# A change to a kernel

A Trainium2 kernel in raw Bass. Each change is traced through the code before it is run; then its result is given, and at the end why.

## The inputs

From the reference program:

~~~python
kernel_name = 'mk_xattn_seq_d4_seqx_r8_3c2079'
~~~

The reference program's inputs, by name, type and shape:

~~~text
x: float32 [8, 128, 256]
ctx_2048: float32 [8, 128, 256]
mask_Bx1xSxS2_ff0: float32 [8, 1, 128, 128]
mask_1x1xSxS2_fc1: float32 [1, 1, 128, 128]
mask_Bx1xSxS2_ff1: float32 [8, 1, 128, 128]
L0_xattn_Wqkv0: float32 [3072, 128]
L0_xattn_Wqkv1: float32 [3072, 128]
L0_xattn_Winj0: float32 [3072, 128]
L0_xattn_Winj1: float32 [3072, 128]
L0_xattn_Wo: float32 [128, 1024]
L0_xattn_bo: float32 [128]
L0_xattn_r_w_bias: float32 [16, 64]
L1_xattn_Wq: float32 [256, 256]
L1_xattn_bq: float32 [256]
L1_xattn_Wk: float32 [256, 64]
L1_xattn_bk: float32 [64]
L1_xattn_Wv: float32 [256, 64]
L1_xattn_bv: float32 [64]
L1_xattn_Wo: float32 [256, 256]
L1_xattn_bo: float32 [256]
L1_xattn_gamma: float32 [256]
L1_xattn_beta: float32 [256]
L2_xattn_ln1_scale: float32 [256]
L2_xattn_ln1_offset: float32 [256]
L2_xattn_wq1: float32 [256, 2048]
L2_xattn_bq1: float32 [2048]
L2_xattn_wk1: float32 [256, 2048]
L2_xattn_bk1: float32 [2048]
L2_xattn_wv1: float32 [256, 2048]
L2_xattn_bv1: float32 [2048]
L2_xattn_wo1: float32 [2048, 256]
L2_xattn_bo1: float32 [256]
L2_xattn_bias_k1: float32 [1, 1, 16, 128]
L2_xattn_bias_v1: float32 [1, 1, 16, 128]
L2_xattn_ln2_scale: float32 [256]
L2_xattn_ln2_offset: float32 [256]
L2_xattn_wq2: float32 [256, 2048]
L2_xattn_bq2: float32 [2048]
L2_xattn_wk2: float32 [256, 2048]
L2_xattn_bk2: float32 [2048]
L2_xattn_wv2: float32 [256, 2048]
L2_xattn_bv2: float32 [2048]
L2_xattn_wo2: float32 [2048, 256]
L2_xattn_bo2: float32 [256]
L2_xattn_bias_k2: float32 [1, 1, 16, 128]
L2_xattn_bias_v2: float32 [1, 1, 16, 128]
L2_xattn_ln_mlp_scale: float32 [256]
L2_xattn_ln_mlp_offset: float32 [256]
L2_xattn_w_fc1: float32 [256, 1024]
L2_xattn_b_fc1: float32 [1024]
L2_xattn_w_fc2: float32 [1024, 256]
L2_xattn_b_fc2: float32 [256]
L3_xattn_ln1_s: float32 [256]
L3_xattn_ln1_b: float32 [256]
L3_xattn_w_qkv: float32 [256, 768]
L3_xattn_b_qkv: float32 [768]
L3_xattn_w_ao: float32 [256, 256]
L3_xattn_b_ao: float32 [256]
L3_xattn_ln2_s: float32 [256]
L3_xattn_ln2_b: float32 [256]
L3_xattn_w_q: float32 [256, 256]
L3_xattn_b_q: float32 [256]
L3_xattn_w_kv: float32 [256, 512]
L3_xattn_b_kv: float32 [512]
L3_xattn_w_co: float32 [256, 256]
L3_xattn_b_co: float32 [256]
L3_xattn_ln3_s: float32 [256]
L3_xattn_ln3_b: float32 [256]
L3_xattn_w1: float32 [256, 1024]
L3_xattn_b1: float32 [1024]
L3_xattn_w2: float32 [1024, 256]
L3_xattn_b2: float32 [256]
~~~

## The kernel

This version passes the check below. Parts that the changes do not touch are left out, as marked.

~~~python
from contextlib import ExitStack
import numpy as np
import concourse.bass as bass
from concourse import mybir
F32 = mybir.dt.float32
F32R = mybir.dt.float32r
ALU = mybir.AluOpType
ACT = mybir.ActivationFunctionType
AX = mybir.AxisListType
P = 128
B = 8
D = 256
# ... lines 13 to 18 left out
COLS = {}
# ... lines 20 to 28 left out
class Shared:
    def __init__(self, nc, ctx, ins):
# ... lines 31 to 48 left out
        self.sm = sb("masked_scores", [P, 4, 512])
# ... lines 50 to 71 left out
        self.amask = sb("additive_mask", [P, B, P])
# ... lines 73 to 92 left out
    def col(self, name):
        at, n = COLS[name]
        return self.cols[:, at:at + n]
# ... lines 96 to 108 left out
        self.sem, self.base = sem, base
def wait(e, count, value):
    if isinstance(count, Count):
        e.wait_ge(count.sem, count.base + value)
    else:
        e.wait_ge(count, value)
PAIRS = [(0, 0), (0, 1), (1, 0)]
PARTS = [(c, *pair) for c in range(KC) for pair in PAIRS]
class Layer0:
# ... lines 118 to 125 left out
    def __init__(self, g):
# ... lines 127 to 135 left out
        self.s_full = s("l0_s_banks_full")
# ... lines 137 to 153 left out
        self.nmax = s("l0_negmax_ready")
# ... lines 155 to 167 left out
        self.u = g.sm[:, :, :].rearrange("p c t -> p (c t)").rearrange("p (b l) -> p b l", b=B)
        flat = [[g.split[:, m, k, :, :].rearrange("p c t -> p (c t)") for k in range(2)] for m in range(2)]
        self.zu = [[a.rearrange("p (b l) -> p b l", b=B) for a in parts] for parts in flat]
        self.q, self.k = ([[parts[:, i, k, :].rearrange("p (b l) -> p b l", b=self.UNITS)
                            for k in range(2)] for i in range(2)] for parts in (g.q_parts, g.k_parts))
# ... lines 173 to 178 left out
        self.ws = [[a.rearrange("p (q m o) -> p q m o", q=2, m=4) for a in parts] for parts in self.flat_ws]
# ... lines 180 to 195 left out
    def at(array, p):
# ... lines 197 to 199 left out
    def load_inputs(self, e):
        g, ins = self.g, self.g.ins
        def sources(half):
            for dst, name, sem in ((self.z, "x_dbl", self.z_loaded), (self.u, "ctx_dbl", self.u_loaded)):
                bs = slice(self.UNITS * half, self.UNITS * (half + 1))
# ... lines 205 to 215 left out
        e.dma_start(g.rows[:, :, :].rearrange("p r n -> p (r n)"),
                    ins["rows"].broadcast_to([P, len(ROWS) * D])).then_inc(self.rest_loaded, 16)
# ... lines 218 to 226 left out
    def group(self, m):
        i, s = divmod(m, 4)
        bank = (self.bQ, self.g.pS[0], self.g.pS[1], self.bQ)[s] if i == 0 else self.bQ
        return i, s // 2, slice((s % 2) * P, (s % 2) * P + P), bank
    def value_bank(self, n):
        return (self.bV, self.g.pT, self.g.pC, self.bV)[n] if n < 4 else self.bV
    def pe(self, e):
        g = self.g
        def project_qk(m):
# ... lines 236 to 244 left out
            bs = slice(self.UNITS * (i // NPAIR), self.UNITS * (i // NPAIR + 1))
# ... lines 246 to 267 left out
        def scores(n):
# ... lines 269 to 273 left out
            for it in range(2):
                for j, (kq, kk) in enumerate(PAIRS):
                    for h in range(2):
                        rows = slice(64 * h, 64 * h + 64)
# ... lines 278 to 280 left out
            mm.then_inc(self.s_full, 1)
# ... lines 282 to 372 left out
    def act(self, e):
# ... lines 374 to 386 left out
        def high_qk(m):
# ... lines 388 to 390 left out
            if q == 0:
                a = e.activation(self.q[i % 2][0][:, :, ls], src, ACT.Identity, bias=self.rwb[i % 2])
# ... lines 393 to 395 left out
        def exps(n, h):
            e.wait_ge(self.nmax, 2 * n + h + 1)
            if n >= 4:
                e.wait_ge(self.t_full, 2 * (n - 4) + 2)
            for it in range(2):
                a = e.activation(self.E[:, n % 4, h, it, :], self.S[h][:, it, :], ACT.Exp,
                                 bias=self.st[:, 1, n % 4, h, it:it + 1],
# ... lines 403 to 441 left out
    def dve(self, e):
        g = self.g
        def maxes(n, h):
            e.wait_ge(self.s_full, n + 1)
            e.tensor_reduce(self.st[:, 1, n % 4, h, :], self.S[h], AX.X, ALU.max, negate=True)\
                .then_inc(self.nmax, 1)
# ... lines 448 to 469 left out
        def low_qk(m):
# ... lines 471 to 473 left out
            if q == 0:
                a = e.scalar_tensor_tensor(out=self.q[i % 2][1][:, :, ls], in0=src, scalar=self.rwb[i % 2],
                                           in1=self.q[i % 2][0][:, :, ls].bitcast(F32),
                                           op0=ALU.add, op1=ALU.subtract)
# ... lines 478 to 482 left out
        def add_sources(c):
# ... lines 484 to 489 left out
            e.scalar_tensor_tensor(out=xs, in0=g.acc[k][:, :], scalar=self.bo, in1=xs,
                                   op0=ALU.add, op1=ALU.add).then_inc(self.f_x, 2)
# ... lines 492 to 540 left out
    def pool(self, e):
        g = self.g
        def low_weights(i, k):
            if k == 0:
                e.wait_ge(self.w_hi, i + 1)
            ws = slice(4 * P * k, 4 * P * (k + 1))
# ... lines 547 to 555 left out
        def normalise(n, h):
            e.wait_ge(self.rec, 2 * n + h + 1)
            e.tensor_tensor(self.E[:, n % 4, h, :, :], self.E[:, n % 4, h, :, :],
                            self.st[:, 3, n % 4, h, :].unsqueeze(2).broadcast_to([P, 2, D]),
                            ALU.mult).then_inc(self.norm, 1)
        def rstd(k):
            two = slice(2 * k, 2 * k + 2)
            e.wait_ge(self.f_aggr, 4 * k + 4)
            e.tensor_scalar(self.ve[:, two, :], self.mv[:, two, :, 1], 1e-5, None, ALU.add)\
                .then_inc(self.f_veps, 1)
            e.wait_ge(self.f_veps, k + 1)
            e.tensor_tensor(self.rs[:, two, :], self.ve[:, two, :],
                            g.eps[:, 1:2].unsqueeze(2).broadcast_to([P, 2, KC]), ALU.pow)\
# ... lines 569 to 610 left out
def row_rstd(s, e, k):
    two = slice(2 * k, 2 * k + 2)
    wait(e, s.aggr, 2 * k + 2)
    e.tensor_scalar(s.ve[:, two], s.mv[:, two, 1], s.eps, None, ALU.add).then_inc(s.veps.sem, 1)
    wait(e, s.veps, k + 1)
    e.tensor_tensor(s.rs[:, two], s.ve[:, two], s.g.eps[:, 1:2].broadcast_to([P, 2]), ALU.pow)\
        .then_inc(s.rstd.sem, 1)
class Norm:
# ... lines 619 to 649 left out
    def evacuate(self, e, c, bank):
        wait(e, self.t_full, c + 1)
        scale, offset = self.cols
        for b in (2 * c, 2 * c + 1):
            for k in range(KC):
                a = e.activation(self.dst[:, k, b * P:b * P + P],
                                 bank[:, (2 * (b % 2) + k) * P:(2 * (b % 2) + k + 1) * P],
                                 ACT.Identity, scale=scale[:, k:k + 1], bias=offset[:, k:k + 1])
            a.then_inc(self.done.sem, 1)
        if self.split:
            for b in (2 * c, 2 * c + 1):
                wait(e, self.done, b + 1)
                ts = slice(b * P, b * P + P)
                e.activation(self.g.split[:, 1, 0, :, ts], self.dst[:, :, ts], ACT.Copy)\
                    .then_inc(self.hi.sem, 1)
    def low(self, e, c):
        for b in (2 * c, 2 * c + 1):
            wait(e, self.hi, b + 1)
            hi, lo = (self.g.split[:, 1, part, :, b * P:b * P + P] for part in range(2))
# ... lines 669 to 691 left out
        for sem, value in self.prev:
# ... lines 693 to 700 left out
class SplitContext:
# ... lines 702 to 707 left out
    def act(self, e):
        g = self.g
        for sem, value in self.free:
            wait(e, sem, value)
        for c in range(KC):
            for half in range(2):
                ts = slice(half * HALF, half * HALF + HALF)
                e.activation(g.split[:, 0, 0, c, ts], g.cT[:, c, ts], ACT.Copy).then_inc(self.hi, 1)
    def dve(self, e):
        g = self.g
        for c in range(KC):
            for half in range(2):
                ts = slice(half * HALF, half * HALF + HALF)
# ... lines 721 to 725 left out
class Project:
# ... lines 727 to 741 left out
    def sp(self, e):
        pass
    def project(self, e, which):
        n = 4 * which
        for half in range(2):
            if half == 1 and not (self.keys_ahead and which == 0):
                for sem, value in self.prev:
                    wait(e, sem, value)
            for m in range(2):
                if n >= 4:
                    wait(e, self.qk, n - 3)
                for c in range(KC):
                    mm = e.matmul(self.banks[n % 4][:, :], self.ws[which][:, c, m * P:m * P + P],
                                  self.srcs[which][:, c, half * HALF:half * HALF + HALF],
                                  start=c == 0, stop=c == KC - 1)
                mm.then_inc(self.full.sem, 1)
                n += 1
    def pe(self, e):
        for sem, value in self.half_prev + self.w_loaded:
            wait(e, sem, value)
        if not self.keys_ahead:
            self.project(e, 0)
        self.project(e, 1)
        width = self.wv.shape[2]
        for b in range(B):
            if b < 4:
                wait(e, self.qk, 5 + b)
            else:
                wait(e, self.vs, b - 3)
            for c in range(KC):
                mm = e.matmul(self.banks[b % 4][:, 0:width], self.kv_src[:, c, b * P:b * P + P],
                              self.wv[:, c, :], start=c == 0, stop=c == KC - 1)
            mm.then_inc(self.full.sem, 1)
    def evacuate(self, e, which):
        n, dst = 4 * which, (self.kT, self.qT)[which]
        for half in range(2):
            for m in range(2):
                wait(e, self.full, n + 1)
                ts = slice(half * HALF, half * HALF + HALF)
                if which == 0 and self.hd == 16:
                    for j in range(2):
                        i = e.activation(dst[:, m, j, ts], self.banks[n % 4][:, :], ACT.Identity,
                                         scale=self.g.head16[:, j:j + 1],
                                         bias=self.bs[0][:, 2 * m + j:2 * m + j + 1])
                else:
                    i = e.activation(dst[:, m, ts], self.banks[n % 4][:, :], ACT.Identity,
                                     bias=self.bs[which][:, m:m + 1])
                i.then_inc(self.qk.sem, 1)
                n += 1
    def act(self, e):
        if not self.keys_ahead:
            self.evacuate(e, 0)
        self.evacuate(e, 1)
    def dve(self, e):
        n = self.hd * self.groups
        wait(e, self.ones, 2)
        for b in range(B):
            wait(e, self.full, 8 + b + 1)
            e.tensor_tensor(self.vx[:, b, :, 0:self.hd],
                            self.banks[b % 4][:, 0:n].rearrange("p (g n) -> p g n", g=self.groups),
                            self.bv[:, 0:n].rearrange("p (g n) -> p g n", g=self.groups),
                            ALU.add).then_inc(self.vs.sem, 1)
    def pool(self, e):
        for sem, value in self.prev:
            wait(e, sem, value)
        flat = self.vx.rearrange("p b g n -> p (b g) n")
        e.memset(flat[:, :, self.hd:self.hd + 1], 1.0).then_inc(self.ones.sem, 1)
        wait(e, self.ones, 1)
        e.memset(flat[:, :, self.hd + 1:32], 0.0).then_inc(self.ones.sem, 1)
    def drained(self):
        return [(self.qk, 8), (self.vs, B), (self.ones, 2)]
class SmallHeads:
    def __init__(self, g, name, project, hd, scale, multiply, masks_ready, wo, bo, x_read, one_mask=False):
        self.g, self.hd, self.scale, self.multiply = g, hd, scale, multiply
        self.n1 = self.cross = None
        self.wo, self.bo, self.x_read, self.one_mask = wo, bo, x_read, one_mask
        self.q_ready = [(project.qk, 8), (project.vs, B), (project.ones, 2)]
        self.keys_ready = [(project.qk, 4)]
        self.masks_ready = masks_ready
        self.per_batch = 2 if hd == 8 else 1
        self.R = R = B * self.per_batch
        self.parts = 2 if multiply else 1
        H = self.parts
        (self.keys, self.s_full, self.scaled, self.masked, self.nmax, self.shifted, self.exp,
# ... lines 826 to 833 stand in the diff
        self.qT = project.qT
        self.kT = project.kT
        self.vx = project.vx
        self.km = g.km[:, :, :].rearrange("p n (j t) -> p n j t", j=4)
        self.sm = [g.sm[:, :, :].rearrange("p n t -> p (n t)")]
        self.sm += [g.E[:, 2 * i:2 * i + 2, :].rearrange("p n t -> p (n t)") for i in range(2)]
        self.PT = [g.PT[:, :, :].rearrange("p n t -> p (n t)"), g.hT[:, :, :].rearrange("p c t -> p (c t)")]
        self.oT = [g.cx_all[:, 512 * i:512 * (i + 1)] for i in range(2)]
        spare = g.bv[:, :, :] if multiply else g.amask[:, 0:4, :].rearrange("p b t -> p (b t)")
        self.cxT = spare if multiply else spare.rearrange("p (n t) -> p n t", n=2)
        self.nm = [g.st[:, 16 * i:16 * (i + 1)] for i in range(3)]
        self.rc = [g.st[:, 144 + 16 * i:160 + 16 * i] for i in range(2)]
        self.bS, self.bT, self.bC, self.bX = g.s4, g.t2, g.c1, g.x1
        self.last_use = None
    def sp(self, e):
        pass
    def unit(self, r):
        return divmod(r, self.per_batch)
    def last_of_batch(self, r):
        return 0 <= r < self.R and (r + 1) % self.per_batch == 0
    def heads(self, slot):
        return slot.rearrange("p (n t) -> p n t", t=P)
    def pool(self, e):
        g = self.g
        for sem, value in self.keys_ready:
            wait(e, sem, value)
        def mask_keys(r):
            b, m = self.unit(r)
            if r >= 3:
                wait(e, self.s_full, r - 2)
            e.tensor_tensor(self.km[:, r % 3], self.kT[:, m, b * P:b * P + P].unsqueeze(1)
# ... lines 865 to 878 stand in the diff
        if not self.multiply:
            mask_keys(0)
            mask_keys(1)
        wait(e, *self.x_read)
        for b in range(B):
            e.tensor_tensor(g.x[:, b, :], g.x[:, b, :], self.bo, ALU.add).then_inc(self.xb.sem, 1)
        for sem, value in self.masks_ready:
# ... lines 886 to 907 stand in the diff
            for c in range(2):
                self.cross.norms[0].rstd_of(e, c)
    def pe(self, e):
        g = self.g
        for sem, value in self.q_ready:
            wait(e, sem, value)
        def scores(r):
            b, m = self.unit(r)
            bs = slice(b * P, b * P + P)
            if r >= 1:
                wait(e, self.scaled, self.parts * r)
            if self.multiply:
                for m in range(2):
                    for c in range(4):
                        rows = slice(32 * c, 32 * c + 32)
                        mm = e.matmul(self.bS[:, c, m * D:m * D + D], self.qT[rows, m, bs],
                                      self.kT[rows, m, :, bs], start=True, stop=True)
            else:
                wait(e, self.keys, r + 1)
                for c in range(4):
                    rows = slice(32 * c, 32 * c + 32)
                    mm = e.matmul(self.bS[:, c, :], self.qT[rows, m, bs], self.km[rows, r % 3],
                                  start=True, stop=True)
            mm.then_inc(self.s_full.sem, 1)
        def transposes(r, half):
            wait(e, self.exp, 2 * r + half + 1)
            if half == 1:
                wait(e, self.pt0, r + 1)
            elif r >= 1:
                wait(e, self.pt1, r)
            for k in range(8):
                at = (8 * half + k) * P
                mm = e.transpose(self.bT[:, k // 4, (k % 4) * P:(k % 4) * P + P],
                                 self.sm[r % 3][:, at:at + P], g.ident)
            mm.then_inc(self.t_full.sem, 1)
        def context(r):
            b, m = self.unit(r)
            wait(e, self.pt0, r + 1)
            wait(e, self.pt1, r + 1)
            if r >= 1:
                wait(e, self.ot, r)
            PT = self.PT[r % 2]
            if self.multiply:
                for c in range(4):
                    for s in range(4):
                        head, at = 8 * (s // 2) + 2 * c + s % 2, (4 * c + s) * P
                        mm = e.matmul(self.bC[32 * s:32 * s + 32, c * P:c * P + P],
                                      self.vx[:, b, head, :], PT[:, at:at + P], start=True, stop=True)
            else:
                for c in range(4):
                    mm = e.matmul(self.bC[32 * c:32 * c + 32, :], self.vx[:, b, 4 * m + c, :],
                                  PT[:, 512 * c:512 * c + 512], start=True, stop=True)
            mm.then_inc(self.c_full.sem, 1)
        def claim(after):
            if self.last_use:
                wait(e, *self.last_use)
            self.last_use = after
        def back_transposes(r):
            wait(e, self.ot, r + 1)
            claim((self.ctx, r + 1))
            for k in range(4):
                mm = e.transpose(self.bX[:, k * P:k * P + P], self.oT[r % 2][:, k * P:k * P + P], g.ident)
            mm.then_inc(self.tb_full.sem, 1)
        def normalised_transposes(b):
            wait(e, self.ctx, self.per_batch * (b + 1))
            claim((self.cx, b + 1))
            for c in range(KC):
                mm = e.transpose(self.bX[:, c * P:c * P + P], g.v[:, b, c * P:c * P + P], g.ident)
            mm.then_inc(self.ct_full.sem, 1)
        def output(b):
            claim((self.x, b + 1))
            for c in range(KC):
                mm = e.matmul(self.bX[:, 0:D], self.cxT[:, b % 2, c * P:c * P + P], self.wo[:, c, :],
                              start=c == 0, stop=c == KC - 1)
            mm.then_inc(self.o_full.sem, 1)
        for t in range(self.R + 6):
            if 0 <= t - 4 < self.R:
                back_transposes(t - 4)
            if t < self.R:
                scores(t)
            if 0 <= t - 2 < self.R:
                transposes(t - 2, 0)
            if self.last_of_batch(t - 5):
                normalised_transposes(self.unit(t - 5)[0])
            if 0 <= t - 3 < self.R:
                context(t - 3)
            if self.last_of_batch(t - 5):
                output(self.unit(t - 5)[0])
            if 0 <= t - 2 < self.R:
                transposes(t - 2, 1)
            if self.cross and t >= self.R + 2:
                self.cross.pe_key(e, t - self.R - 2)
    def act(self, e):
        g = self.g
# ... lines 1002 to 1019 stand in the diff
                wait(e, self.c_full, r - 1)
            e.activation(self.PT[r % 2][:, 1024 * half:1024 * half + 1024],
                         self.bT[:, :, :].rearrange("p n t -> p (n t)"), ACT.Copy)\
                .then_inc((self.pt0, self.pt1)[half].sem, 1)
        def evacuate_c(r):
            wait(e, self.c_full, r + 1)
            if r >= 2:
                wait(e, self.tb_full, r - 1)
            e.activation(self.oT[r % 2], self.bC[:, :], ACT.Copy).then_inc(self.ot.sem, 1)
        def evacuate_ct(b):
            wait(e, self.ct_full, b + 1)
            if b >= 2:
                wait(e, self.o_full, b - 1)
            e.activation(self.cxT[:, b % 2, :], self.bX[:, 0:D], ACT.Copy).then_inc(self.cx.sem, 1)
        if self.cross:
            self.cross.act_first(e)
        for t in range(self.R + 6):
            if self.multiply:
                if 0 <= t - 4 < self.R:
                    evacuate_c(t - 4)
                if 0 <= t - 2 < self.R:
                    exps(t - 2, 0)
                    exps(t - 2, 1)
                if self.last_of_batch(t - 5):
                    evacuate_ct(self.unit(t - 5)[0])
                if 0 <= t - 2 < self.R:
                    evacuate_t(t - 2, 0)
            else:
                if 0 <= t - 2 < self.R:
                    exps(t - 2, 1)
                if self.last_of_batch(t - 5):
                    evacuate_ct(self.unit(t - 5)[0])
                if 0 <= t - 2 < self.R:
                    evacuate_t(t - 2, 0)
                if 0 <= t - 3 < self.R:
                    evacuate_c(t - 3)
                if 0 <= t - 1 < self.R:
                    exps(t - 1, 0)
                if 0 <= t - 2 < self.R:
                    evacuate_t(t - 2, 1)
            if self.cross and t >= self.R + 2:
                self.cross.act_key(e, t - self.R - 2)
    def dve(self, e):
        g, hd = self.g, self.hd
        for sem, value in self.masks_ready:
            wait(e, sem, value)
        def scale_and_mask(r, part=0):
            b = 0 if self.one_mask else self.unit(r)[0]
            n = 4 // self.parts
            if part == 0:
                wait(e, self.s_full, r + 1)
                if r >= 3:
                    wait(e, self.t_full, 2 * (r - 3) + 2)
            e.scalar_tensor_tensor(out=self.heads(self.sm[r % 3])[:, 4 * n * part:4 * n * (part + 1), :],
                                   in0=self.heads(self.bS[:, n * part:n * (part + 1), :]
                                                  .rearrange("p c t -> p (c t)")),
                                   scalar=self.scale,
                                   in1=g.mask[:, b, :].unsqueeze(1).broadcast_to([P, 4 * n, P]),
                                   op0=ALU.mult, op1=ALU.mult if self.multiply else ALU.add)\
                .then_inc(self.scaled.sem, 1)
# ... lines 1080 to 1086 stand in the diff
                            self.heads(self.sm[r % 3])[:, n * part:n * (part + 1), :], AX.X, ALU.max,
                            negate=True).then_inc(self.nmax.sem, 1)
        def evacuate_t(r):
            wait(e, self.t_full, 2 * r + 2)
            if r >= 2:
                wait(e, self.c_full, r - 1)
            e.tensor_copy(self.PT[r % 2][:, 1024:2048], self.bT[:, :, :].rearrange("p n t -> p (n t)"))\
                .then_inc(self.pt1.sem, 1)
        def normalise(r):
            b, m = self.unit(r)
            wait(e, self.tb_full, r + 1)
            bank = self.bX[:, :].rearrange("p (n k) -> p n k", k=32)
            e.reciprocal(self.rc[r % 2], bank[:, :, hd]).then_inc(self.rec.sem, 1)
            wait(e, self.rec, r + 1)
            e.tensor_tensor(g.v[:, b, 16 * hd * m:16 * hd * (m + 1)].rearrange("p (n d) -> p n d", d=hd),
                            bank[:, :, 0:hd], self.rc[r % 2].unsqueeze(2).broadcast_to([P, 16, hd]),
                            ALU.mult).then_inc(self.ctx.sem, 1)
        def add_x(b):
            wait(e, self.xb, b + 1)
            wait(e, self.o_full, b + 1)
            e.tensor_tensor(g.x[:, b, :], self.bX[:, 0:D], g.x[:, b, :], ALU.add).then_inc(self.x.sem, 1)
        for t in range(self.R + 6):
            if self.multiply:
                if 0 <= t - 3 < self.R:
                    evacuate_t(t - 3)
                if 0 <= t - 4 < self.R:
                    normalise(t - 4)
                if 0 <= t - 1 < self.R:
                    maxes(t - 1, 0)
                if t < self.R:
                    scale_and_mask(t, 0)
                if 0 <= t - 1 < self.R:
                    maxes(t - 1, 1)
                if t < self.R:
                    scale_and_mask(t, 1)
                if self.last_of_batch(t - 5):
                    add_x(self.unit(t - 5)[0])
            else:
                if 0 <= t - 4 < self.R:
                    normalise(t - 4)
                if t < self.R:
                    scale_and_mask(t)
                if self.last_of_batch(t - 5):
                    add_x(self.unit(t - 5)[0])
                if t < self.R:
                    maxes(t)
            if self.cross:
                first = self.cross.norms[0]
                for c in range(2):
                    if t == self.R:
                        self.n1.statistics(e, c)
                    if t == self.R + 1 + c:
                        self.n1.finish(e, c)
                        first.statistics(e, c)
                    if t == self.R + 3 + c:
                        first.normalise(e, c)
    def drained(self):
        return [(self.x, B)]
class NormRows:
    def __init__(self, g, name, x_ready, eps, gamma, beta):
        self.g, self.x_ready, self.eps, self.gamma, self.beta = g, x_ready, eps, gamma, beta
        (self.stats, self.aggr, self.veps, self.rstd, self.scaled, self.x) = g.counts(
            "norm_rows", stats_ready=B, mean_var_ready=B, var_eps_ready=GROUPS, rstd_ready=GROUPS,
            scaled_ready=B, x_ready=B)
        self.bn = g.st[:, 64:112].rearrange("p (b k) -> p b k", b=B)
        self.mv = g.st[:, 112:128].rearrange("p (b k) -> p b k", b=B)
        self.ve = g.st[:, 128:136]
        self.rs = g.st[:, 136:144]
    def statistics(self, e, c):
        g = self.g
        row_stats(self, e, c)
        for b in (2 * c, 2 * c + 1):
            wait(e, self.aggr, b + 1)
            e.scalar_tensor_tensor(out=g.x[:, b, :], in0=g.x[:, b, :], scalar=self.mv[:, b, 0:1],
                                   in1=self.gamma, op0=ALU.subtract, op1=ALU.mult)\
                .then_inc(self.scaled.sem, 1)
    def rstd_of(self, e, c):
        row_rstd(self, e, c)
    def finish(self, e, c):
        g = self.g
        wait(e, self.rstd, c + 1)
        for b in (2 * c, 2 * c + 1):
            wait(e, self.scaled, b + 1)
            e.scalar_tensor_tensor(out=g.x[:, b, :], in0=g.x[:, b, :], scalar=self.rs[:, b:b + 1],
                                   in1=self.beta, op0=ALU.mult, op1=ALU.add).then_inc(self.x.sem, 1)
class Mlp:
# ... lines 1173 to 1185 left out
        for sem, value in self.w_free:
# ... lines 1187 to 1189 left out
    def pool(self, e):
        wait(e, self.norm.h, B)
        for b in range(B):
            e.tensor_tensor(self.g.x[:, b, :], self.g.x[:, b, :], self.b2, ALU.add)\
# ... lines 1194 to 1197 left out
        for half in range(2):
# ... lines 1199 to 1221 left out
    def act(self, e):
        g = self.g
        for n in range(16):
            half, f = divmod(n, 8)
            wait(e, self.f_full, n + 1)
            e.activation(self.gT[half][:, f, :], self.bF[n % 4][:, :], self.func,
                         bias=self.b1[:, f:f + 1]).then_inc(self.gelu.sem, 1)
# ... lines 1229 to 1231 left out
    def dve(self, e):
        g = self.g
        for b in range(B):
            wait(e, self.xb, b + 1)
            wait(e, self.o_full, b + 1)
            e.tensor_tensor(g.x[:, b, :], self.bO[b % 2][:, 0:D], g.x[:, b, :], ALU.add)\
# ... lines 1238 to 1240 left out
class CrossLayers:
# ... lines 1242 to 1253 left out
    def __init__(self, g, a1, n1, split, bo, norms, w_free):
# ... lines 1255 to 1267 left out
        self.s_full, self.s_free = s("l2_s_bank_full"), s("l2_s_bank_free_by_act")
        self.nmax, self.rec = s("l2_negmax_ready"), s("l2_recip_ready")
# ... lines 1270 to 1283 left out
        self.w_qk = [[a.rearrange("p (q c n) -> p q c n", q=2, c=KC) for a in parts]
                     for parts in self.flat_qk]
        self.flat_v = [[g.wv_parts[:, i, k, :] for k in range(2)] for i in range(2)]
        self.w_v = [[a.rearrange("p (c n) -> p c n", c=KC) for a in parts] for parts in self.flat_v]
        self.flat_wo = [[g.wo_parts[:, i, k, :] for k in range(2)] for i in range(2)]
        self.wo = [[a.rearrange("p (h n) -> p h n", h=2) for a in parts] for parts in self.flat_wo]
# ... lines 1290 to 1295 left out
        self.qT = [a.rearrange("p (h t) -> p h t", h=2)
                   for a in (g.qT[:, :], g.sm[:, :, :].rearrange("p n t -> p (n t)"))]
# ... lines 1298 to 1316 left out
        i, half = self.block(n // 4)
# ... lines 1318 to 1332 left out
    def load_rows(self, e, i):
        rows = self.weights("bv", i)[i % NPAIR:i % NPAIR + 1]
        e.dma_start(self.g.bv[:, :, :].rearrange("p k n -> p (k n)"), rows.broadcast_to([P, 2 * D]))\
# ... lines 1336 to 1339 left out
        for sem, value in self.w_free:
# ... lines 1341 to 1365 left out
        i, half = self.block(k)
        which, h = divmod(j, 2)
# ... lines 1368 to 1391 left out
    def pe(self, e):
        g = self.g
        issued = {"t": 0, "v": 0}
        def project_v(n):
# ... lines 1396 to 1401 left out
            if n < 2:
                wait(e, self.a1.scaled, self.a1.R)
# ... lines 1404 to 1410 left out
        def scores(n):
# ... lines 1412 to 1422 left out
            mm.then_inc(self.s_full, 1)
# ... lines 1424 to 1485 left out
    def evacuate(self, e, m):
        k, j = m
        i, half = self.block(k)
        which, h = divmod(j, 2)
        e.wait_ge(self.qk_full, self.place[m] + 1)
        bank = self.group_bank(m)
        if which == 0:
            a = e.activation(self.kT[i % 2][:, h, 4 * half:4 * half + 4, 0:P],
                             bank[:, :].rearrange("p (b t) -> p b t", b=4),
                             ACT.Identity, bias=self.k_cols[:, i, h:h + 1])
        else:
            a = e.activation(self.qT[i % 2][:, h, half * HALF:half * HALF + HALF], bank[:, :],
                             ACT.Identity, bias=self.qb[:, i, h:h + 1], scale=self.SCALE)
# ... lines 1499 to 1503 left out
    def high_qk(self, e, i, k):
# ... lines 1505 to 1509 left out
        ws = slice(512 * k, 512 * (k + 1))
# ... lines 1511 to 1527 left out
    def act(self, e):
        g = self.g
        def exps(n):
            e.wait_ge(self.nmax, n + 1)
            if n >= 4:
                e.wait_ge(self.t_full, n - 3)
            for h in range(2):
                a = e.activation(self.E[:, n % 4, h, :], self.bS[:, h * (P + 1):(h + 1) * (P + 1)],
                                 ACT.Exp, bias=self.st[:, 1, n % 4, h:h + 1],
# ... lines 1537 to 1573 left out
    def dve(self, e):
        g = self.g
        def evacuate_v(n):
# ... lines 1577 to 1579 left out
            e.tensor_tensor(g.v[:, n % B, :], self.value_bank(n)[:, 0:D], self.bv[i % 2], ALU.add)\
                .then_inc(self.v_ready, 1)
        def maxes(n):
            e.wait_ge(self.s_full, n + 1)
            e.tensor_reduce(self.st[:, 1, n % 4, :], self.bS[:, 0:2 * (P + 1)]
                            .rearrange("p (h t) -> p h t", h=2), AX.X, ALU.max, negate=True)\
                .then_inc(self.nmax, 1)
        def normalise(n):
# ... lines 1588 to 1590 left out
            e.tensor_tensor(self.E[:, n % 4, :, 0:P], self.E[:, n % 4, :, 0:P],
                            self.st[:, 3, n % 4, :].unsqueeze(2).broadcast_to([P, 2, P]),
                            ALU.mult).then_inc(self.norm, 1)
        def evacuate_c(n):
# ... lines 1595 to 1600 left out
            bias = self.learnt_v[:, i, :]
            e.tensor_tensor(hi, src, bias.unsqueeze(2).broadcast_to([P, 2, P]), ALU.add)\
                .then_inc(self.c_hi, 1)
            e.wait_ge(self.c_hi, n + 1)
            for h in range(2):
                a = e.scalar_tensor_tensor(out=lo[:, h, :], in0=src[:, h, :], scalar=bias[:, h:h + 1],
                                           in1=hi[:, h, :].bitcast(F32), op0=ALU.add, op1=ALU.subtract)
            a.then_inc(self.ctx, 1)
        def add_x(layer, c):
            e.wait_ge(self.acc_done, self.ADD[layer][c] - 3)
            for b in (2 * c, 2 * c + 1):
                e.wait_ge(self.xb, B * layer + b + 1)
                e.tensor_tensor(g.x[:, b, :], g.acc[c][:, (b % 2) * D:(b % 2) * D + D], g.x[:, b, :],
                                ALU.add).then_inc(self.x, 1)
# ... lines 1615 to 1665 left out
    def learnt_keys(self, e, i):
        if i >= 2:
            e.wait_ge(self.s_full, self.last_unit(i - 2) + 1)
        for h in range(2):
            e.tensor_copy(self.kT[i % 2][:, h, :, P], self.learnt_k[:, i, h:h + 1].broadcast_to([P, B]))\
# ... lines 1671 to 1677 left out
    def pool(self, e):
        g = self.g
        first, n1 = self.norms[0], self.n1
        def add_bias(layer, b):
            wait(e, self.norms[layer].h, b + 1)
            e.tensor_tensor(g.x[:, b, :], g.x[:, b, :], self.bo[layer], ALU.add).then_inc(self.xb, 1)
# ... lines 1684 to 1767 left out
        self.sem = g.sem(f"{name}_loaded")
    def sp(self, e):
        for sem, value in self.free:
# ... lines 1771 to 1778 left out
class AdditiveMask:
    def __init__(self, g, name, loaded, free):
        self.g, self.loaded, self.free = g, loaded, free
        self.sem = g.sem(f"{name}_amask_ready")
    def pool(self, e):
        for sem, value in self.loaded + self.free:
            wait(e, sem, value)
        e.tensor_scalar(self.g.amask[:, :, :], self.g.mask[:, :, :], -1.0, 10000.0, ALU.add, ALU.mult)\
# ... lines 1787 to 1861 left out
        for sem, value in self.prev:
# ... lines 1863 to 1877 left out
def layout(a):
# ... lines 1879 to 1891 left out
    wk = np.broadcast_to(f["L1_xattn_Wk"].reshape(D, 8, 1, 8), (D, 8, 4, 8)).reshape(D, D)
    bk = np.broadcast_to(f["L1_xattn_bk"].reshape(8, 1, 8), (8, 4, 8)).reshape(D)
# ... lines 1894 to 1933 left out
        np.eye(P, dtype=np.float32), (row // 8 % 4 == np.arange(4)[None, :]).astype(np.float32),
# ... lines 1935 to 1946 left out
~~~

## The check

Each version is built for the chip and then run in the instruction-level simulator with its race detector on. The run must end, and the outputs must be finite and agree with the reference within bounds. A version can fail by a data race, a semaphore race, a deadlock, NaN or inf, wrong values, a read of memory that it has not written, or a refusal by the build. The simulator fills memory that was never written with NaN and refuses most reads of bytes that still belong to an earlier tile.

## Change 1, to the kernel above

~~~diff
--- before.py
+++ after.py
@@ -826,8 +826,8 @@
          self.t_full, self.pt0, self.pt1, self.c_full, self.ot, self.tb_full, self.rec, self.ctx,
          self.xb, self.ct_full, self.cx, self.o_full, self.x) = g.counts(
             "small_heads", keys_masked=0 if multiply else R, scores_in_bank=R, scores_scaled=H * R,
-            scores_masked=4 * R if multiply else 0, negmax_ready=H * R,
-            scores_shifted=R if multiply else 4 * R, exp_ready=2 * R, transposed_in_bank=2 * R,
+            scores_masked=16 * H * R if multiply else 0, negmax_ready=H * R,
+            scores_shifted=4 * R, exp_ready=2 * R, transposed_in_bank=2 * R,
             probsT_half0_ready=R, probsT_half1_ready=R, contextT_in_bank=R, contextT_ready=R,
             context_in_bank=R, recip_ready=R, context_ready=R, x_plus_bias_ready=B,
             normalised_in_bank=B, normalisedT_ready=B, output_in_bank=B, x_ready=B)
@@ -865,14 +865,14 @@
                             .broadcast_to([P, 4, P]),
                             g.head8.unsqueeze(2).broadcast_to([P, 4, P]), ALU.mult)\
                 .then_inc(self.keys.sem, 1)
-        def add_masks(r, c):
+        def add_masks(r, part):
             b = 0 if self.one_mask else self.unit(r)[0]
-            wait(e, self.scaled, 2 * r + c // 2 + 1)
-            s = self.heads(self.sm[r % 3])[:, 4 * c:4 * c + 4, :]
-            e.tensor_tensor(s, s, g.amask[:, b, :].unsqueeze(1).broadcast_to([P, 4, P]), ALU.add)\
-                .then_inc(self.masked.sem, 1)
+            wait(e, self.scaled, 2 * r + part + 1)
+            e.dma_start(self.heads(self.sm[r % 3])[:, 8 * part:8 * part + 8, :],
+                        g.amask[:, b, :].unsqueeze(1).broadcast_to([P, 8, P]), accum_op=ALU.add)\
+                .then_inc(self.masked.sem, 16)
         def shift(r, c):
-            wait(e, self.nmax, self.parts * (r + 1))
+            wait(e, self.nmax, 2 * r + c // 2 + 1 if self.multiply else r + 1)
             s = self.heads(self.sm[r % 3])[:, 4 * c:4 * c + 4, :]
             e.tensor_tensor(s, s, self.nm[r % 3][:, 4 * c:4 * c + 4].unsqueeze(2).broadcast_to([P, 4, P]),
                             ALU.add).then_inc(self.shifted.sem, 1)
@@ -886,22 +886,21 @@
             wait(e, sem, value)
         if self.cross:
             self.cross.pool_first(e)
-        if self.multiply:
-            for r in range(self.R + 1):
-                if r < self.R:
-                    add_masks(r, 0)
-                    add_masks(r, 1)
-                if r >= 1:
-                    shift(r - 1, 3)
-                if r < self.R:
-                    add_masks(r, 2)
-                    add_masks(r, 3)
-        else:
-            for r in range(self.R):
-                if r + 2 < self.R:
-                    mask_keys(r + 2)
-                for c in range(4):
-                    shift(r, c)
+        for r in range(self.R):
+            if self.multiply:
+                for part in range(2):
+                    add_masks(r, part)
+                    for c in range(2 * part, 2 * part + 2):
+                        if r >= 1:
+                            shift(r - 1, c)
+                if r == self.R - 1:
+                    for c in range(4):
+                        shift(r, c)
+                continue
+            if r + 2 < self.R:
+                mask_keys(r + 2)
+            for c in range(4):
+                shift(r, c)
         if self.cross:
             for c in range(2):
                 self.n1.rstd_of(e, c)
@@ -1002,18 +1001,8 @@
         def exps(r, half):
             s = self.sm[r % 3]
             whole = slice(1024 * half, 1024 * half + 1024)
-            if not self.multiply:
-                wait(e, self.shifted, 4 * r + 2 * half + 2)
-                a = e.activation(s[:, whole], s[:, whole], ACT.Exp)
-            else:
-                wait(e, self.nmax, 2 * r + half + 1)
-                for n in range(8 * half, 8 * half + (8, 4)[half]):
-                    at = slice(n * P, n * P + P)
-                    a = e.activation(s[:, at], s[:, at], ACT.Exp, bias=self.nm[r % 3][:, n:n + 1])
-                if half == 1:
-                    wait(e, self.shifted, r + 1)
-                    a = e.activation(s[:, 1536:2048], s[:, 1536:2048], ACT.Exp)
-            a.then_inc(self.exp.sem, 1)
+            wait(e, self.shifted, 4 * r + 2 * half + 2)
+            e.activation(s[:, whole], s[:, whole], ACT.Exp).then_inc(self.exp.sem, 1)
         def evacuate_t(r, half):
             wait(e, self.t_full, 2 * r + half + 1)
             if r >= 2:
@@ -1080,7 +1069,7 @@
         def maxes(r, part=0):
             n = 16 // self.parts
             if self.multiply:
-                wait(e, self.masked, 4 * r + 2 * part + 2)
+                wait(e, self.masked, 16 * (2 * r + part + 1))
             else:
                 wait(e, self.scaled, r + 1)
             e.tensor_reduce(self.nm[r % 3][:, n * part:n * (part + 1)],
~~~

### Trace

**Step 1. Hunks in order.**
- Hunk 1 changes the counts of `masked` from 4R to 16·H·R (32R in multiply mode) and of `shifted` from R to 4R.
- Hunk 2 turns the Pool add into `e.dma_start(..., accum_op=ALU.add)` over 8 heads of `sm[r % 3]`, with source `g.amask` and +16 on `masked`. It also changes the `nmax` wait of `shift`.
- Hunk 3 reorders the Pool loop: two DMAs per unit, with all four shifts of unit r-1 between and after them, and four more at the end.
- Hunk 4 makes `exps` use `shifted` only, with no bias and one wide activation per half.
- Hunk 5 makes `maxes` wait for `16 * (2 * r + part + 1)`.

**Step 2. Counts.** In multiply mode H = 2. There are 2R DMAs at 16 each, so 32R = 16·H·R. The shifts number 4R. `shifted` gets 4(R-1) in the loop for r = 1..R-1, plus 4 at the last trip, which is 4R. When `multiply` is false `masked` stays 0 and `shifted` stays 4R. How `g.counts` assigns a base to a semaphore is in omitted lines. No judgement can be made about mixing with other users of that semaphore.

**Step 3. Is the DMA legal?** It is issued by the `pool` method, and the DMA page of the Trainium skill allows per-element accumulate only for DMAs issued from GpSimd. Destination and source are both SBUF, with no PSUM. The destination is `[P, 8, 128]`: dim 0 is the partition and heads 8·part..8·part+7 are contiguous, each element named once. The source repeats 128 columns with step 0, and a source may repeat. Each DMA has 128 partitions in dim 0, so all 16 engines take part. Nothing printed makes the operands illegal.

**Step 4. Do accumulates overlap other accesses of the same bytes?** Part 0 covers columns 0..1023 and part 1 covers 1024..2047. `scale_and_mask(r, 0)` writes heads 0..7 and increments `scaled` to 2r+1. DMA (r,0) waits for exactly that, and DMA (r,1) waits for 2r+2. The bytes of the two DMAs are disjoint. The next readers are `maxes(r, part)`, then `shift(r, c)` behind `nmax`. So safety from each DMA to its reader rests wholly on the `masked` wait.

**Step 5. Can Pool and DVE deadlock?** DVE at trip t runs `maxes(t-1,0)`, `scale(t,0)`, `maxes(t-1,1)`, `scale(t,1)`.
- First trip: scaled = 1, 2, and Pool issues both DMAs for r = 0.
- t = 1: `maxes(0,0)` waits 16, nmax = 1, then `scale(1,0)` gives 3. Pool DMA (1,0) passes on 3, shifts (0,0) and (0,1) wait nmax ≥ 1, DMA (1,1) waits scaled 4, and shifts (0,2) and (0,3) wait nmax ≥ 2. All of these come from DVE work already reachable.
- Middle trip r = 5: DMA (5,0) waits 11. The shifts of unit 4 wait nmax 9, then 10. DMA (5,1) waits 12.
- DVE at t = 5 first runs `evacuate_t(2)`, which needs `t_full` 6. That needs `exp` 6, and `exps(2,1)` needs `shifted` 12. Shifts of unit 2 are issued in Pool trip r = 3, which needs only scaled 7 and 8 from DVE t = 3. No cycle there.
- Last trip r = R-1: the final shifts wait nmax 2R, given by `maxes(R-1,1)` at DVE t = R. That closes as well.

**Step 6. Exp on ACT.** Removed waits: `nmax` at 2r+half+1 and `shifted` at r+1. The bias reads of `nm` by ACT are gone too. `exps(r,0)` waits 4r+2, after shifts 0 and 1. `exps(r,1)` waits 4r+4. Pool shifts each increment on completion, and reach heads 0..15 in order of c. The new activation covers 1024 columns whose four-head groups were all shifted. Arithmetic is unchanged: exp(s + negmax). `nm[r % 3]` is rewritten by `maxes(r+3,0)` at t = r+4. By then DVE has run `evacuate_t(r)` at t = r+3, behind transposes, exp and all shifts of r. Ordered.

**Step 7. Does the removal of Pool compute lose order between DMA increments?** The old adds were Pool instructions finishing one by one. The new ones are asynchronous. The question is whether DMA (r,1) can be in flight before DMA (r,0) has landed. DMA (r,1) needs three things: `scaled` ≥ 2r+2, the prior `shift(r-1,0)` and `shift(r-1,1)` issued (nmax ≥ 2r-1), and Pool program order. `scale(r,1)` sits on DVE behind `maxes(r-1,1)`, which waits `masked` ≥ 16·2r, and this excludes DMA (r,0). The next wait that includes DMA (r,0) is `maxes(r,0)` at 16(2r+1), which DVE issues in trip r+1, after `scale(r,1)`. So nothing makes DMA (r,1) wait for DMA (r,0).

**Step 8. Numbers at r = 0.** `scaled` reaches 1 and then 2 with no DVE wait on `masked`. Pool issues DMA (0,0), then DMA (0,1). Both add 16 to `masked`. `maxes(0,0)` waits for base+16. Eight completions of (0,0) and eight of (0,1) reach 16, as does (0,1) complete alone. The DMA page of the skill says exactly this: two DMAs in flight on one semaphore let the wait pass before the earlier one has landed, and being on one queue or engine does not order their writes. Hence the wait for 16 can be met by different increments. DVE would then reduce heads 0..7 while the accumulate is still writing. The same occurs at r = 5: value 160 before, wait 176, two DMAs able to supply it.

**Step 9. Is there a closer elsewhere?** The pair is bounded: `maxes(r,1)` waits 16(2r+2), the full sum for unit r. DMA (r+1,0) needs `scaled` 2r+3, produced by `scale(r+1,0)` after `maxes(r,0)` but before `maxes(r,1)`. So DMA (r+1,0) may also run while (r,1) is outstanding, and the wait at 16(2r+2) is equally ambiguous. No wait on `masked` stands on Pool.

**Step 10. Weighing.** Counts, progress, exp coverage and reuse of `nm` hold. The remaining fault is structural on every unit: overlapping DMAs share `masked` and intermediate values are waited on. A data race on `sm` follows from it, but the ambiguous wait is the root and is met first, at `maxes(0,0)`. The main doubt is whether the detector treats one Pool queue's DMAs as completing in order, in which case the version would run clean. The forecast is a semaphore race.

Verdict before the run: it fails with a semaphore race (chance of passing: 22 in 100).

### Result

The version failed with a semaphore race.

~~~text
SemaphoreRace: DVE (I-16837) waits for semaphore $150 small_heads_scores_masked >= 16, which can be met by Pool (I-18113) (incremented it to 16) and also by Pool (I-18115) (incremented it to 32): on hardware the wait may pass after either.
~~~

## Trying a fix

Step 8 found it: the wait of DVE (I-16837) is `maxes(0, 0)` at 16, while Pool (I-18113) and (I-18115) are DMAs (0,0) and (0,1). One Pool wait before each later DMA also closes step 9's pair, with no new semaphore.

~~~diff
--- before.py
+++ after.py
@@ -869,4 +869,6 @@
             b = 0 if self.one_mask else self.unit(r)[0]
             wait(e, self.scaled, 2 * r + part + 1)
+            if r or part:
+                wait(e, self.masked, 16 * (2 * r + part))
             e.dma_start(self.heads(self.sm[r % 3])[:, 8 * part:8 * part + 8, :],
                         g.amask[:, b, :].unsqueeze(1).broadcast_to([P, 8, P]), accum_op=ALU.add)\
~~~

Each DMA is issued only after all earlier increments of `masked` have landed, so its own 16 come after those that any earlier DVE wait counted. Both parts and unit boundaries are covered. The totals stay 32R, and Pool waits only for DMAs already issued, so no cycle arises. The remaining risk is a fault past `maxes(0, 0)` that the first stop hid, such as left-out handling of `amask` or of the semaphore's base. Chance of passing: 85 in 100.

The patched version passed the check.

The run confirms that the message is gone and the version passes; the patched version was not run on a chip. The patch cures the ambiguous wait but adds more order than needed: no two mask DMAs overlap now, though their bytes are disjoint, and Pool's later shifts stand behind the new wait too. The guard `if r or part` was not tested alone. The forecast's word on `amask` and the base rests on left-out lines.

## Why change 1 failed

The message says that the wait may pass after either DMA, and the Trainium skill's page "DMA: Bandwidth & Descriptors" gives the reason: each transfer's 16 increments come from engines that finish independently, so an intermediate count does not tell which of two DMAs in flight has landed. A DMA's increment that a wait for DMAs did not count is safe only when it is ordered after the wait or after the increments that the wait counted. Before the change the adds were Pool compute instructions, whose increments of 1 came in program order, so each count named one add.

A chip could be harmed too (not run): the reduction could read heads 0 to 7 before the accumulate lands, and a shift could write bytes that the accumulate later overwrites.

The trace in hindsight. The forecast was right. Steps 7 and 8 decided it, and their values for r = 5, 160 before and 176 waited for, recount correctly.

Step 5 is false where it says the Pool trip r = 3 "needs only scaled 7 and 8 from DVE t = 3". The shifts of unit 2 in that trip also wait for `nmax` 5 and 6, from `maxes(2, 0)` and `maxes(2, 1)` in DVE trip 3, so its finding of no cycle stands.

The result settles the doubt in step 10: the detector does not take two DMAs' increments of one semaphore as landing in order merely because they share the Pool queue. In the patched version DMA (r, 1) and DMA (r+1, 0) of step 9 can no longer overlap: Pool waits for 16(2r+2) before it issues the second, so its increments come after all that `maxes(r, 1)` counts.

To carry over. When compute instructions that count on one semaphore become DMAs, check for each intermediate wait whether a DMA on that semaphore that the wait does not count can be issued before the wait has passed and before the increments it counts have landed; if so, the count does not tell which transfer landed.
